# A change to a kernel

A Trainium2 kernel in raw Bass. Each change is traced through the code before it is run; then its result is given, and at the end why.

## The inputs

From the reference program:

~~~python
kernel_name = 'mk_macaron_d2_jaxref_r8_fcd4b0'
~~~

The reference program's inputs, by name, type and shape:

~~~text
L0_attn_x: float32 [16, 256, 128]
L0_attn_Wq: float32 [256, 128]
L0_attn_bq: float32 [256]
L0_attn_Wk: float32 [256, 128]
L0_attn_bk: float32 [256]
L0_attn_Wv: float32 [128, 128]
L0_attn_bv: float32 [128]
L0_attn_Wo: float32 [128, 128]
L0_attn_bo: float32 [128]
L0_attn_head_norm_w: float32 [16, 8]
L0_attn_lq1: float32 [16, 8]
L0_attn_lk1: float32 [16, 8]
L0_attn_lq2: float32 [16, 8]
L0_attn_lk2: float32 [16, 8]
L0_ffn_router_w: float32 [8, 128]
L0_ffn_experts_bias: float32 [8]
L0_ffn_w1: float32 [8, 128, 256]
L0_ffn_w3: float32 [8, 128, 256]
L0_ffn_w2: float32 [8, 256, 128]
L0_ffn_sw1: float32 [1, 128, 256]
L0_ffn_sw3: float32 [1, 128, 256]
L0_ffn_sw2: float32 [1, 256, 128]
L1_attn_q_w: float32 [128, 128]
L1_attn_k_w: float32 [128, 128]
L1_attn_v_w: float32 [128, 128]
L1_attn_o_w: float32 [128, 128]
L1_attn_cs_w1: float32 [32, 128]
L1_attn_cs_b1: float32 [32]
L1_attn_cs_w2: float32 [16, 32]
L1_attn_cs_b2: float32 [16]
L1_attn_decay_params: float32 [16, 8]
L1_ffn_ln_gamma: float32 [128]
L1_ffn_ln_beta: float32 [128]
L1_ffn_fc1_q: int32 [128, 512]
L1_ffn_fc1_scales: float32 [1, 512]
L1_ffn_fc1_bias: float32 [512]
L1_ffn_fc2_q: int32 [512, 128]
L1_ffn_fc2_scales: float32 [4, 128]
L1_ffn_fc2_bias: float32 [128]
~~~

## The kernel

This version passes the check below. Parts that the changes do not touch are left out, as marked.

~~~python
from contextlib import ExitStack
import numpy as np
import concourse.bass as bass
from concourse import mybir
F32 = mybir.dt.float32
F32R = mybir.dt.float32r
F16 = mybir.dt.float16
BF16 = mybir.dt.bfloat16
I32 = mybir.dt.int32
ALU = mybir.AluOpType
ACT = mybir.ActivationFunctionType
AX = mybir.AxisListType
P = 128
TG = 4
GN = TG * P
LN_EPS = 1e-5
REGION = 4096 + 256
PAD = 16
SLOT = 256
SLOTS = 39
# ... lines 21 to 27 stand in the diff
class Counted:
    def __init__(self, engine, sem):
        self.engine, self.sem, self.n = engine, sem, 0
# ... lines 31 to 35 left out
class Names:
# ... lines 37 to 43 left out
    def sem(self, name):
        sem = self.nc.alloc_semaphore(f"{self.prefix}_{name}")
        self.sems.append(sem)
        return sem
    def sb(self, name, shape, dt):
        return self.ctx.enter_context(self.nc.sbuf_tensor(f"{self.prefix}_{name}", shape, dt))
    def ps(self, name, shape, dt):
        return self.ctx.enter_context(self.nc.psum_tensor(f"{self.prefix}_{name}", shape, dt))
# ... lines 52 to 58 left out
        self.engine, self.sem, self.per_round = engine, sem, per_round
    def begin(self, g):
        self.g, self.k = g, 0
    def __call__(self, instruction, apart=None):
# ... lines 63 to 74 left out
        D, E = w["router_T"].shape
        NE, H = E + 1, w["w1"].shape[2]
        NC = H // P
        nm = Names(nc, ctx, "exp")
# ... lines 79 to 86 left out
        self.earlier = nm.sb("earlier", [P, P], F16)
# ... lines 88 to 101 left out
        self.before = nm.sb("before", [P, P], F32)
# ... lines 103 to 112 left out
        w, E = self.w, self.region.shape[1]
# ... lines 114 to 121 left out
def sorted_moe(nc, tag, x, ident, neghalf, made, ew, first_layer, fetched_here, x_in=None, later=None, deq=None, ahead=0, fetch=None, begin=None):
    w = ew.w
    E = ew.router_hi.shape[1]
    NE = E + 1
    H = ew.up_hi.shape[3]
    NC = H // P
    NT = x.shape[1] - TG
    NG = NT // TG
    TB = 2 * TG
    BATCHES = [(ahead, NG)] if ahead else [(0, 1), (1, 2)] + [(g, g + 2) for g in range(2, NG, 2)]
    assert ahead in (0, NG - 1)
    NB = len(BATCHES)
    J = SLOT // P
    XR, HR, YR = 8, 4, 4
# ... lines 136 to 144 stand in the diff
    items = halves[:lead]
    for s in range(SLOTS):
        items.append(("slot", s))
        if (s + 1) % apart == 0 and (s + 1) // apart <= between:
            items += halves[lead + (s + 1) // apart - 1:][:1]
# ... lines 150 to 155 stand in the diff
        kind, n = items[i]
        if kind == "slot":
            return n + 1 if n + 1 < SLOTS else None
        return 0 if i + 1 == at["slot", 0] else None
# ... lines 160 to 171 left out
    with ExitStack() as ctx:
        nm = Names(nc, ctx, tag)
        if first_layer:
# ... lines 175 to 211 left out
        before = nm.sb("before", [P, E], F32)
# ... lines 213 to 223 left out
        expert_tab = nm.sb("expert_tab", [P, SLOTS], I32)
        own_region = nm.sb("own_region", [P, SLOTS], F32)
        place = nm.sb("place", [P, 2, J], F32)
        dest = nm.sb("dest", [P, SLOTS, J], I32)
        xg = nm.sb("xg", [P, XR, J, ROW], F16)
        xgT = nm.sb("xgT", [P, 2, 2, SLOT], F16)
# ... lines 230 to 233 left out
        y_sb = nm.sb("y_sb", [P, YR, J, P], F32)
        if fetched_here:
            yg = fetch.yg if fetch else nm.sb("yg", [P, YG, TG, 2, P], F32)
        if deq:
            w1 = nm.sb("w1", list(deq.hi1.shape), F32)
            w1g = nm.sb("w1g", list(deq.hi1.shape), F32)
        t_ps = nm.ps("t_ps", [P, 2, 2 * GN], F16)
        g_ps = nm.ps("g_ps", [P, 2, 512], F32)
        u_ps = nm.ps("u_ps", [P, 2, 512], F32)
        o_ps = nm.ps("o_ps", [P, 2, 512], F32)
# ... lines 244 to 250 stand in the diff
        up_split = nm.sem("up_split")
        last_up_split = nm.sem("last_up_split")
        down_hi_done = nm.sem("down_hi_done")
# ... lines 254 to 268 left out
        rows_ready = nm.sem("rows_ready")
        scattered = nm.sem("scattered")
        scattered_first = nm.sem("scattered_first")
        gap_ready = nm.sem("gap_ready")
        tgap_ready = nm.sem("tgap_ready")
        tables_ready = nm.sem("tables_ready")
# ... lines 275 to 298 left out
        s_hi = nm.sem("s_hi")
        s_lo = nm.sem("s_lo")
        s_done = nm.sem("s_done")
# ... lines 302 to 309 stand in the diff
            if begin:
                begin.load(sp)
            if first_layer:
                for e in [E] + list(range(E)):
                    w1, w3 = (w["sw1"][0], w["sw3"][0]) if e == E else (w["w1"][e], w["w3"][e])
                    sp.dma_start(up[:, e, 0, :], w1).then_inc(up_in[e], 16)
                    sp.dma_start(up[:, e, 1, :], w3).then_inc(up_in[e], 16)
                sp.dma_start(down[:, 0:E], w["w2"].rearrange("e (c p) d -> p e c d", p=P)).then_inc(down_in, 16)
                sp.dma_start(down[:, E], w["sw2"][0].rearrange("(c p) d -> p c d", p=P)).then_inc(down_in, 16)
            if later:
                later.load(sp)
            if first_layer:
                sp.wait_ge(zeroed, 2)
                spare = ew.xs[E * REGION:E * REGION + P * PAD]
                sp.dma_start(spare.rearrange("(p r) d -> p (r d)", p=P), ew.zeros[:]).then_inc(spare_in, 16)
            def fetch_rows(s):
                row = sp.value_load(row_tab[0:1, s:s + 1], min_val=0, max_val=E * REGION + P * PAD - SLOT)
# ... lines 327 to 330 left out
                sp.dma_start(xg[:, s % XR], ew.xs[bass.ds(row, SLOT)].rearrange("(j p) d -> p j d", p=P)).then_inc(row_in[s % XR], 16)
            def store_rows(s):
                sp.wait_ge(y_ready, s + 1)
                sp.dma_start(ew.y_slots[s * SLOT:(s + 1) * SLOT].rearrange("(j p) d -> p j d", p=P), y_sb[:, s % YR]).then_inc(y_stored[s % YR], 16)
            if first_layer:
                sp.wait_ge(scattered_first, 2 * FULL_GROUPS * TG * 16)
                sp.wait_ge(tables_ready, 1)
                n_stored = 0
                for s in range(SLOTS):
                    if s == FULL:
                        for n in range(n_stored, FULL - 5):
                            store_rows(n)
                        n_stored = FULL - 5
                        sp.wait_ge(scattered, (2 * (NG - FULL_GROUPS) * TG + 2) * 16)
                        sp.wait_ge(spare_in, 16)
                        sp.wait_ge(tables_ready, 2)
# ... lines 347 to 349 left out
                        n_stored += 1
                for n in range(n_stored, SLOTS):
                    store_rows(n)
# ... lines 353 to 361 stand in the diff
            if fetched_here:
                for t in range(TG):
                    sp.dma_start(yg[:, 0, t], ew.results[:, t]).then_inc(tile_in[t], 16)
# ... lines 365 to 372 left out
        def _(pool):
# ... lines 374 to 377 left out
            def scatter(g):
                if g >= ahead:
                    batch = next(b for b in range(NB) if BATCHES[b][0] <= g < BATCHES[b][1])
                    pool.wait_ge(rows_ready, batch + 1)
                    pool.wait_ge(xn_lo, g - ahead + 1)
                for t in range(g * TG, (g + 1) * TG):
                    for k in range(2):
# ... lines 385 to 391 stand in the diff
                    nc.gpsimd.tensor_tensor(ew.up_lo[:, e], up[:, e], ew.up_hi[:, e], ALU.subtract).then_inc(last_up_split, 1)
            def pads():
                pool.wait_ge(pads_ready, 1)
                for k, unit in enumerate((PAD, 1)):
                    nc.gpsimd.indirect_dma_start(
                        out=ew.xs.rearrange("(n r) d -> n (r d)", r=unit),
                        out_offset=bass.IndirectOffsetOnAxis(ap=pad_rows[:, k:k + 1], axis=0),
                        in_=ew.zeros[:, 0:unit * ROW], in_offset=None).then_inc(scattered, 16)
            def send(s):
                pool.wait_ge(dest_ready, s + 1)
                pool.wait_ge(y_ready, s + 1)
                for j in range(J):
# ... lines 404 to 406 left out
            if first_layer:
# ... lines 408 to 427 left out
        def _(a):
# ... lines 429 to 472 left out
            def keep_y(s):
                i = at["slot", s]
                a.wait_ge(y_in_psum, i + 1)
                if s >= YR:
                    a.wait_ge(y_stored[s % YR], 16 * (1 if first_layer else J) * (s // YR))
                nc.scalar.activation(y_sb[:, s % YR].rearrange("p j d -> p (j d)"), o_ps[:, i % 2, 0:J * P], ACT.Copy).then_inc(y_ready, 1)
# ... lines 479 to 522 left out
        def _(dve):
# ... lines 524 to 541 left out
            def low(g):
                dve.wait_ge(xn_hi, g - ahead + 1)
                rows_of = xh_of(g)
                nc.vector.tensor_tensor(rows_of[:, :, P:2 * P], xn[:, g % 2], rows_of[:, :, 0:P], ALU.subtract).then_inc(xn_lo, 1)
# ... lines 546 to 553 left out
            def route(b):
# ... lines 555 to 561 left out
                nc.vector.tensor_tensor(gap[:, tiles], top[:, 0, 0:n], top[:, 1, 0:n], ALU.subtract).then_inc(gap_ready, 1)
# ... lines 563 to 565 left out
            def place_rows(b):
# ... lines 567 to 571 left out
                with nc.allow_low_precision(reason="whole numbers below 2**24"):
                    nc.vector.tensor_reduce(rows[:, :, tiles], placed[:, :, 0:n], op=ALU.add, axis=AX.X).then_inc(rows_ready, 1)
# ... lines 574 to 589 left out
            def fill_tables(slots, part):
# ... lines 591 to 594 left out
                if part == 1:
                    with nc.allow_low_precision(reason="whole numbers below 2**24"):
                        nc.vector.tensor_reduce(expert_tab[:, slots], passed[:, 0:n], op=ALU.add, axis=AX.X)
# ... lines 598 to 601 left out
            def make_full_tables():
                nslots = NT * P // SLOT
                step(nc.vector.tensor_tensor(n_of[:], run[:], ew.region[:], ALU.subtract))
                step(nc.vector.tensor_tensor(filled[:], n_of[:].unsqueeze(2).broadcast_to([P, E, nslots]),
                                             ew.slot_row[:, 1:nslots + 1].unsqueeze(1).broadcast_to([P, E, nslots]), ALU.is_ge))
                step(nc.vector.tensor_reduce(slots_of[:], filled[:], op=ALU.add, axis=AX.X))
                step(nc.vector.tensor_scalar(slots_of[:], slots_of[:], float(SLOT), None, ALU.mult))
                nc.vector.tensor_scalar(jump[:], slots_of[:], -1.0, float(REGION), ALU.mult, ALU.add)
                step(nc.vector.tensor_tensor_scan(upto[:], all_one[:], slots_of[:], 0.0, ALU.mult, ALU.add))
                step(nc.vector.tensor_tensor(before[:], upto[:], slots_of[:], ALU.subtract))
                nc.vector.tensor_scalar(taken[:, 0:E], upto[:], float(FULL * SLOT), None, ALU.min)
# ... lines 613 to 620 stand in the diff
                rest_of = slice(FULL, SLOTS)
                if part == 0:
                    step(nc.vector.tensor_tensor(n_of[:], run[:], ew.region[:], ALU.subtract))
                    if FULL:
                        step(nc.vector.tensor_tensor(n_of[:], n_of[:], taken[:, 0:E], ALU.subtract))
                    step(nc.vector.tensor_tensor(filled[:], n_of[:].unsqueeze(2).broadcast_to([P, E, nslots]),
                                                 ew.slot_row[:, 0:nslots].unsqueeze(1).broadcast_to([P, E, nslots]), ALU.is_gt))
                if part == 1:
                    step(nc.vector.tensor_reduce(slots_of[:], filled[:], op=ALU.add, axis=AX.X))
                    step(nc.vector.tensor_scalar(slots_of[:], slots_of[:], float(SLOT), None, ALU.mult))
                    step(nc.vector.tensor_scalar(jump[:], slots_of[:], -1.0, float(REGION), ALU.mult, ALU.add))
                if part == 2:
                    if FULL:
                        step(nc.vector.tensor_tensor(jump[:], jump[:], taken[:, 1:E + 1], ALU.add))
                        step(nc.vector.tensor_tensor(jump[:], jump[:], taken[:, 0:E], ALU.subtract))
                    step(nc.vector.tensor_tensor_scan(upto[:], all_one[:], slots_of[:], 0.0, ALU.mult, ALU.add))
                if part in (3, 4, 5):
                    fill_tables(rest_of, part - 3)
# ... lines 639 to 646 stand in the diff
                    step(nc.vector.tensor_tensor(shift_a[:], before[:], ew.region[:], ALU.subtract))
                    nc.vector.tensor_copy(bounds[:, 0], ew.region[:])
                    step(nc.vector.tensor_tensor(bounds[:, 1], ew.region[:], taken[:, 0:E], ALU.add))
                if part == 1:
                    step(nc.vector.tensor_tensor(shift_b[:], upto[:], slots_of[:], ALU.subtract))
                    step(nc.vector.tensor_tensor(shift_b[:], shift_b[:], bounds[:, 1], ALU.subtract))
                    step(nc.vector.tensor_scalar(shift_b[:], shift_b[:], float(FULL * SLOT), None, ALU.add))
                if part == 2:
                    nc.vector.tensor_tensor(jumps[:, 1], shift_b[:], shift_a[:], ALU.subtract)
                    nc.vector.tensor_copy(jumps[:, 0, 0:1], shift_a[:, 0:1])
                    step(nc.vector.tensor_tensor(jumps[:, 0, 1:], shift_a[:, 1:], shift_b[:, 0:E - 1], ALU.subtract))
            def find_places(part):
                flat = rows[:].rearrange("p k t -> p (k t)")
                if part == 0:
                    step(nc.vector.tensor_tensor(beyond[:], flat.unsqueeze(2).broadcast_to([P, 2 * NT, 2 * E]),
                                                 bounds[:].rearrange("p k e -> p (k e)").unsqueeze(1).broadcast_to([P, 2 * NT, 2 * E]), ALU.is_ge))
                if part == 1:
                    step(nc.vector.tensor_tensor(beyond[:], beyond[:], jumps[:].rearrange("p k e -> p (k e)").unsqueeze(1).broadcast_to(
                        [P, 2 * NT, 2 * E]), ALU.mult))
# ... lines 666 to 672 left out
            def split_low(e, n):
                dve.wait_ge(up_hi_done, n + 1)
                nc.vector.tensor_tensor(ew.up_lo[:, e], up[:, e], ew.up_hi[:, e], ALU.subtract).then_inc(up_split, 1)
            def split_down(part):
# ... lines 677 to 681 left out
                nc.vector.tensor_tensor(ew.down_lo[:, part], down[:, part], ew.down_hi[:, part], ALU.subtract).then_inc(down_split, 1)
# ... lines 683 to 690 left out
            def shared_low(g):
                for c in range(NC):
# ... lines 693 to 695 left out
                        dve.wait_ge(s_done, (n - HR) // NC + 1)
                    nc.vector.tensor_tensor(h_lo[:, n % HR], h[:, c], h_hi[:, n % HR], ALU.subtract).then_inc(s_lo, 1)
            def shared_add(g):
# ... lines 699 to 730 stand in the diff
                    dve.wait_ge(u_ready, at["slot", s - 2] + 1)
                nc.vector.tensor_copy(xgT[:, s % 2].rearrange("p a n -> p (a n)"), t_ps[:, s % 2, 0:2 * SLOT]).then_inc(gT_ready, 1)
            def address(s):
                words = xg[:, s % XR, :, 2 * P:].bitcast(F32)
                step(nc.vector.scalar_tensor_tensor(place[:, s % 2], words[:, :, 0], own_region[:, s:s + 1], words[:, :, 1],
                                                    ALU.not_equal, ALU.add))
                nc.vector.tensor_tensor(dest[:, s], place[:, s % 2], ew.own_row[:, s], ALU.min).then_inc(dest_ready, 1)
            def item_low(i):
# ... lines 739 to 741 left out
                nc.vector.tensor_tensor(h_lo[:, i % HR], h[:, i % 2], h_hi[:, i % HR], ALU.subtract).then_inc(lo_ready, 1)
            def item_h(i):
                dve.wait_ge(act_ready, i + 1)
                dve.wait_ge(u_ready, i + 1)
                nc.vector.tensor_tensor(h[:, i % 2], act[:, i % 2], u_ps[:, i % 2], ALU.mult).then_inc(h_ready, 1)
            def item_add(i):
# ... lines 748 to 753 stand in the diff
                if s is not None:
                    keep_gT(s)
                    if not first_layer:
                        address(s)
                if i >= 1:
                    item_low(i - 1)
                if i >= 3 and items[i - 3][0] == "shared":
                    item_add(i - 3)
                item_h(i)
# ... lines 763 to 769 left out
            nc.vector.memset(either[:], 0.0)
            if first_layer:
                nc.vector.memset(ew.ones[:], 1.0)
# ... lines 773 to 779 stand in the diff
                place_rows(0)
                item(1)
# ... lines 782 to 791 stand in the diff
                shift_of(0)
                if first_layer:
                    dve.wait_ge(ew.consts_in, ew.CONSTS)
# ... lines 795 to 797 left out
            if first_layer:
# ... lines 799 to 805 left out
                nc.vector.tensor_tensor(ew.router_lo[:], ew.router[:], ew.router_hi[:], ALU.subtract).then_inc(router_split, 1)
# ... lines 807 to 812 left out
            order = [E] + list(range(E - POOL_SPLITS)) if first_layer else []
            for g in range(0 if ahead else NG + 3):
# ... lines 815 to 820 left out
                    route(b)
                    place_rows(b)
                if 0 <= g - 2 < NG:
# ... lines 824 to 829 stand in the diff
                    shared_add(g - 3)
                if g + 3 < NG:
                    shift_of(g + 3)
                if order and (g == 0 or g >= 3):
                    split_low(order.pop(0), max(g - 2, 0))
                if first_layer and g == 1:
                    split_down(slice(E, NE))
                if first_layer and g == NG + 1:
# ... lines 838 to 846 stand in the diff
                    make_tables(i - 4)
                if first_layer and 10 <= i <= 12:
                    prepare_places(i - 10)
                if first_layer and i in PLACES_AT:
                    find_places(PLACES_AT.index(i))
                item(i)
            item_low(NI - 1)
            for i in range(NI, NI + 3):
                if items[i - 3][0] == "shared":
# ... lines 856 to 858 left out
            dve.wait_ge(s_added, shared_upto(NI) if ahead else NG)
# ... lines 860 to 884 left out
        def _(pe):
# ... lines 886 to 894 left out
            def router_product(g):
                pe.wait_ge(xT_ready, g - ahead + 1)
                if g > ahead:
                    pe.wait_ge(rows_ready, sum(end <= g for _, end in BATCHES))
                for t in range(TG):
                    cols = slice(t * P, (t + 1) * P)
                    out = r_ps[:, g * TG + t]
                    parts = [(0, ew.router_hi), (0, ew.router_lo), (1, ew.router_hi)]
# ... lines 903 to 905 left out
            def ranks(b):
# ... lines 907 to 909 left out
                if b >= 2:
                    pe.wait_ge(rows_ready, b - 1)
# ... lines 912 to 917 left out
            def shared_up(g):
                for c in range(NC):
                    n = g * NC + c
                    for which, ps, done in ((0, g_ps, s_g), (1, u_ps, s_u)):
                        if n >= 2:
                            pe.wait_ge(s_act if which == 0 else s_h, n - 1)
                        cols = slice(c * P, (c + 1) * P)
# ... lines 925 to 927 left out
            def shared_down(g):
# ... lines 929 to 931 left out
                for t in range(TG):
                    n = 0
                    cols = slice(t * P, (t + 1) * P)
# ... lines 935 to 951 left out
            def expert_of(s):
                if FULL and s == FULL:
                    pe.wait_ge(tables_ready, 2)
# ... lines 955 to 970 left out
            def half_up(k):
                i = at["shared", k]
                g, rows_of = k * J // TG, slice(k * SLOT % GN, k * SLOT % GN + SLOT)
                for which, ps, done in ((0, g_ps, g_ready), (1, u_ps, u_ready)):
                    if i >= 2:
                        pe.wait_ge(act_ready if which == 0 else h_ready, i - 1)
                    for c in range(NC):
                        for n, (wt, part) in enumerate(((ew.up_hi, 0), (ew.up_hi, 1), (ew.up_lo, 0))):
                            last = nc.tensor.matmul(ps[:, i % 2, c * SLOT:(c + 1) * SLOT], wt[:, E, which, c * P:(c + 1) * P],
# ... lines 980 to 986 left out
                    else:
                        pe.wait_ge(s_added, shared_upto(i - 2))
            def half_down(k):
# ... lines 990 to 995 stand in the diff
                        cols = slice(c * SLOT + j * P, c * SLOT + (j + 1) * P)
                        for hp, wp in ((h_hi, ew.down_hi), (h_hi, ew.down_lo), (h_lo, ew.down_hi)):
                            last = nc.tensor.matmul(o_ps[:, i % 2, j * P:(j + 1) * P], hp[:, i % HR, cols], wp[:, E, c],
# ... lines 999 to 1001 left out
            def expert_down(s):
                e = experts.pop(s)
                i = at["slot", s]
                pe.wait_ge(lo_ready, i + 1)
                bank_read(i)
                for j in range(J):
                    n = 0
                    for c in range(NC):
                        cols = slice(c * SLOT + j * P, c * SLOT + (j + 1) * P)
                        for hp, wp in ((h_hi, ew.down_hi), (h_hi, ew.down_lo), (h_lo, ew.down_hi)):
                            rhs = wp[:, bass.ds(e, 1), c].rearrange("p a d -> p (a d)")
                            last = nc.tensor.matmul(o_ps[:, i % 2, j * P:(j + 1) * P], hp[:, i % HR, cols], rhs,
# ... lines 1014 to 1016 left out
            pe.wait_ge(router_split, 1) if first_layer else None
            if not ahead:
                transpose_x(0)
            for g in range(0 if ahead else NG + 3):
# ... lines 1021 to 1031 left out
                if 1 <= g <= NG:
                    if first_layer and g == 1:
                        pe.wait_ge(up_split, 1)
                    shared_up(g - 1)
            if first_layer:
# ... lines 1037 to 1045 left out
            def item_down(i):
                kind, n = items[i]
                if kind == "slot":
# ... lines 1049 to 1059 stand in the diff
                expert_of(0)
                transpose_rows(0)
            for i in range(NI):
                if ahead and i == 1:
# ... lines 1064 to 1076 stand in the diff
                if ahead and i == 2:
                    ranks(0)
                if i >= 2:
                    item_down(i - 2)
            item_down(NI - 2)
            item_down(NI - 1)
# ... lines 1083 to 1085 left out
        nm = Names(nc, ctx, "fetched")
# ... lines 1087 to 1090 left out
class DiffWeights:
    def __init__(self, nc, ctx, w):
        self.w = w
        nm = Names(nc, ctx, "later")
# ... lines 1095 to 1118 left out
class LastWeights:
    def __init__(self, nc, ctx, w):
# ... lines 1121 to 1123 left out
        nm = Names(nc, ctx, "last")
        self.q1 = nm.sb("q1", [P, F], I32)
        self.q2 = nm.sb("q2", [P, F // P, P], I32)
        self.s1 = nm.sb("s1", [P, F], F32)
        self.s2 = nm.sb("s2", [P, F // P, P], F32)
        self.cols = nm.sb("cols", [P, 2 + F // P], F32)
        self.bias2 = nm.sb("bias2", [P, P], F32)
# ... lines 1131 to 1136 left out
        self.ffn_in = nm.sem("ffn_in")
        self.lin_in = nm.sem("lin_in")
    def load(self, sp):
        w = self.w
        sp.dma_start(self.q1[:], w["fc1_q"]).then_inc(self.ffn_in, 16)
        sp.dma_start(self.s1[:], w["fc1_scales"].broadcast_to(self.s1.shape)).then_inc(self.ffn_in, 16)
        sp.dma_start(self.q2[:], w["fc2_q"].rearrange("(c p) d -> p c d", p=P)).then_inc(self.ffn_in, 16)
        sp.dma_start(self.s2[:], w["fc2_scales"].unsqueeze(0).broadcast_to(self.s2.shape)).then_inc(self.ffn_in, 16)
        sp.dma_start(self.cols[:], w["ffn1_cols"]).then_inc(self.ffn_in, 16)
        sp.dma_start(self.bias2[:], w["fc2_bias"].broadcast_to([P, P])).then_inc(self.ffn_in, 16)
# ... lines 1147 to 1153 left out
    FFN_LOADS, LIN_LOADS = 6 * 16, 7 * 16
# ... lines 1155 to 1157 left out
        nm = Names(nc, ctx, "deq")
        self.NC = F // P
        self.hi1 = nm.sb("fc1_hi", [P, F], F16)
        self.lo1 = nm.sb("fc1_lo", [P, F], F16)
        self.w2 = nm.sb("w2", [P, self.NC, P], F32)
        self.bias1 = nm.sb("bias1", [P, self.NC], F32)
        self.bias2 = later.bias2
        self.bias2_parts = nm.sb("bias2_parts", [P, P], BF16)
        self.share = nm.sb("share", [P, P], BF16)
        self.left = nm.sb("left", [P, 2, P], F32)
class NextNorm:
    def __init__(self, nc, ctx, tiles, done):
        nm = Names(nc, ctx, "next")
# ... lines 1171 to 1181 left out
def quantized_ffn(nc, tag, x, ident, neghalf, made, w, out_tiles=None, stored=None, ew=None, fetch=None, following=None):
    NC = w.NC
    NG = x.shape[1] // TG - 1
    with ExitStack() as ctx:
        nm = Names(nc, ctx, tag)
# ... lines 1187 to 1269 left out
        def _(a):
# ... lines 1271 to 1275 left out
            def silu(g, c):
# ... lines 1277 to 1279 left out
                nc.scalar.activation(y[:, g % 2, c], y_ps[:, c], ACT.Silu, bias=w.bias1[:, c:c + 1]).then_inc(y_ready, 1)
# ... lines 1281 to 1297 left out
        def _(dve):
# ... lines 1299 to 1339 left out
            def low(g):
                dve.wait_ge(hT_hi_ready, g + 1)
                nc.vector.tensor_tensor(hT_lo[:, g % 2], t_ps[:], hT_hi[:, g % 2], ALU.subtract).then_inc(hT_ready, 1)
# ... lines 1343 to 1407 left out
        def _(pe):
# ... lines 1409 to 1415 left out
            def up(g, c):
# ... lines 1417 to 1420 left out
                parts = [(w.hi1, hT_hi), (w.hi1, hT_lo), (w.lo1, hT_hi)]
# ... lines 1422 to 1424 left out
            def down(g):
# ... lines 1426 to 1431 left out
                for t in range(TG):
                    cols = slice(t * P, (t + 1) * P)
# ... lines 1434 to 1446 left out
def diff_attention(nc, tag, x, ident, neghalf, made, later, ew, routed):
# ... lines 1448 to 1450 left out
    S = 2 * P
# ... lines 1452 to 1461 left out
    KB = 64
# ... lines 1463 to 1478 left out
    with ExitStack() as ctx:
        nm = Names(nc, ctx, tag)
# ... lines 1481 to 1628 left out
        rows_ready = nm.sem("rows_ready")
        scattered = [nm.sem(f"scattered{i}") for i in range(2)]
# ... lines 1631 to 1664 left out
        def _(sp):
# ... lines 1666 to 1716 left out
            if routed:
                for i in range(2):
                    sp.wait_ge(scattered[i], len(range(i, routed - 1, 2)) * 2 * TG * 16)
        @block.gpsimd
        def _(pool):
# ... lines 1722 to 1769 left out
            def scatter(g, i):
                if i == 0:
                    pool.wait_ge(rows_ready, g + 1)
                    pool.wait_ge(n_lo, g + 1)
                t, k = divmod(i, 2)
                nc.gpsimd.indirect_dma_start(
                    out=ew.xs, out_offset=bass.IndirectOffsetOnAxis(ap=ew.rows[:, k, g * TG + t:g * TG + t + 1], axis=0),
                    in_=ew.xh[:, g % 2, t], in_offset=None).then_inc(scattered[g % 2], 16)
            def turn(A, B, C, D, par):
                norms, routes, places, sends = groups(D)
                for u in range(STEPS):
# ... lines 1781 to 1783 left out
                    if A is not None:
                        if u in (12, 13):
                            j = u - 12
                            pool.wait_ge(pack_hi, A * 4 + 1 + j)
                            nc.gpsimd.tensor_tensor(q_pack[:, j, :, HD:2 * HD], rot[:, j, 0:MAPS],
                                                    q_pack[:, j, :, 0:HD], ALU.subtract).then_inc(pack_lo_q, 1)
                        if u in (16, 17):
                            j = u - 16
                            pool.wait_ge(pack_hi, A * 4 + 3 + j)
                            nc.gpsimd.tensor_tensor(k_pack[:, j, :, 2 * HD:3 * HD], rot[:, j, MAPS:],
                                                    k_pack[:, j, :, 0:HD], ALU.subtract).then_inc(pack_lo_k, 1)
# ... lines 1795 to 1824 left out
        def _(a):
# ... lines 1826 to 1851 left out
            def turn(A, B, C, D, par):
                norms, routes, places, sends = groups(D)
                for u in range(STEPS):
# ... lines 1855 to 1869 left out
                    if norms is not None:
                        if u in NORMALISE_AT:
                            normalise(norms, NORMALISE_AT[u])
                        if u == 18:
                            a.wait_ge(n_xn_ready, len(NORMALISE_AT) * (norms + 1))
                            if norms >= 2:
                                a.wait_ge(scattered[norms % 2], norms // 2 * 2 * TG * 16)
# ... lines 1877 to 1936 left out
        def _(dve):
# ... lines 1938 to 1951 left out
            dve.wait_ge(later.diff_in, later.DIFF_LOADS)
            share = o[:, 0].rearrange("p h d -> p (h d)")
            nc.vector.memset(share, 1.0 / P).then_inc(share_ready, 1)
            def fold_bias():
# ... lines 1956 to 1963 left out
                nc.vector.tensor_tensor(wqkv_lo[:], folded, wqkv_hi[:], ALU.subtract).then_inc(prepared, 1)
# ... lines 1965 to 1970 left out
            def prepare_packs():
                nc.vector.tensor_copy(ident_h[:], ident[:]).then_inc(prepared, 1)
                dve.wait_ge(v_zeroed, 1)
                for rows, at in ((slice(0, KB), HD), (slice(KB, P), 3 * HD)):
                    nc.vector.memset(v[rows, :, :, :, at:at + 1].rearrange("p a b c d -> p (a b c) d"), 1.0).then_inc(packs_ready, 1)
# ... lines 1976 to 2036 left out
            def norm_part(g, u):
# ... lines 2038 to 2052 left out
                if u == 19:
                    dve.wait_ge(n_hi, g + 1)
                    nc.vector.tensor_copy(n_words[:, g % 2, :, 1], ew.pair_row[:, g * TG:(g + 1) * TG])
                    nc.vector.tensor_tensor(ew.xh[:, g % 2, :, P:2 * P], n_xn[:], ew.xh[:, g % 2, :, 0:P], ALU.subtract).then_inc(n_lo, 1)
# ... lines 2057 to 2094 left out
            def number_rows(g):
                own.settle()
                with nc.allow_low_precision(reason="whole numbers below 2**24"):
                    nc.vector.tensor_reduce(ew.rows[:, :, g * TG:(g + 1) * TG], placed[:], op=ALU.add, axis=AX.X).then_inc(rows_ready, 1)
# ... lines 2099 to 2145 left out
            def turn(A, B, C, D, par):
                norms, routes, places, sends = groups(D)
                for u in range(STEPS):
# ... lines 2149 to 2172 left out
                    if A is not None:
# ... lines 2174 to 2181 left out
                        if u == 3:
                            dve.wait_ge(xT_hi_ready, A + 1)
                            nc.vector.scalar_tensor_tensor(xT_lo[:], m_ps[:, 0, 0:S], 1.0, xT_hi[:],
                                                           ALU.add, ALU.subtract).then_inc(xT_ready, 1)
# ... lines 2186 to 2216 left out
        def _(pe):
# ... lines 2218 to 2238 left out
            def scores_T(C, e):
# ... lines 2240 to 2250 left out
                cols = out[:, 0:len(equal) * wd].rearrange("p (n q) -> p n q", q=wd)[:, :, 0:KB]
# ... lines 2252 to 2285 left out
            def router_product(g):
                pe.wait_ge(n_xT_ready, g + 1)
                for t in range(TG):
                    cols = slice(t * P, (t + 1) * P)
# ... lines 2290 to 2310 left out
            def turn(A, B, C, D, par):
                norms, routes, places, sends = groups(D)
                for u in range(STEPS):
# ... lines 2314 to 2351 left out
                    if u == 5 and D is not None:
# ... lines 2353 to 2366 left out
                        for j in range(2):
                            for c in range(4):
                                at = (c % 2) * S + j * P
# ... lines 2370 to 2454 left out
            pe.wait_ge(later.diff_in, later.DIFF_LOADS)
# ... lines 2456 to 2459 left out
def linear_attention(nc, tag, x, ident, neghalf, made, later, norm):
# ... lines 2461 to 2463 left out
    S = 2 * P
# ... lines 2465 to 2469 left out
    with ExitStack() as ctx:
        nm = Names(nc, ctx, tag)
# ... lines 2472 to 2495 left out
        o_ps = nm.ps("o_ps", [P, 2, GN], F32)
# ... lines 2497 to 2556 left out
        def _(a):
            a.wait_ge(later.lin_in, later.LIN_LOADS)
# ... lines 2559 to 2616 left out
        def _(dve):
# ... lines 2618 to 2639 left out
            def low(g, b):
                dve.wait_ge(xT_hi_ready, g + 1)
                nc.vector.tensor_tensor(xT_lo[:, b], tkq_ps[:], xT_hi[:, b], ALU.subtract).then_inc(xT_ready, 1)
# ... lines 2643 to 2649 left out
            dve.wait_ge(later.lin_in, later.LIN_LOADS)
# ... lines 2651 to 2680 left out
            def add_out(g, b):
                dve.wait_ge(y_used, (g + 1) * NF)
                xs = x[:, bass.ds(g * TG, TG)].rearrange("p t d -> p (t d)")
                nc.vector.tensor_tensor(xs, xs, o_ps[:, b], ALU.add).then_inc(x_added, 1)
# ... lines 2685 to 2784 left out
def build(nc, phases, x_d, const, ins, out_d):
    T = x_d.shape[0] * x_d.shape[1] // P
    NG = T // TG
    with ExitStack() as ctx:
        nm = Names(nc, ctx, "all")
# ... lines 2790 to 2796 left out
        later = DiffWeights(nc, ctx, ins)
# ... lines 2798 to 2819 left out
        last = LastWeights(nc, ctx, ins)
# ... lines 2821 to 2852 left out
    E = d["router_T"].shape[1]
# ... lines 2854 to 2891 left out
def program(nc, arrays, phases="abcdef"):
    ins = {k: nc.dram_tensor(f"in_{k}", v.shape, mybir.dt.from_np(v.dtype), kind="ExternalInput").ap()
# ... lines 2894 to 2904 left out
~~~

## The check

Each version is built for the chip and then run in the instruction-level simulator with its race detector on. The run must end, and the outputs must be finite and agree with the reference within bounds. A version can fail by a data race, a semaphore race, a deadlock, NaN or inf, wrong values, a read of memory that it has not written, or a refusal by the build. The simulator fills memory that was never written with NaN and refuses most reads of bytes that still belong to an earlier tile.

## Change 1, to the kernel above

~~~diff
--- before.py
+++ after.py
@@ -21,7 +21,7 @@
 ROW = 2 * P + 4
 NO_TOKEN = 1 << 20
 LAMBDA_INIT = 0.8 - 0.6
-LEAD = (10, 3, 9)
+LEAD = (7, 4, 8)
 ADDED = 1
 FULL_GROUPS = 6
 FETCH_RING = 4
@@ -136,9 +136,13 @@
     YG = 2 if first_layer else 4
     AHEAD = 4
     LAST = -3.0e38
-    FULL = -(-(2 * FULL_GROUPS * GN - E * (SLOT - 1)) // SLOT) if first_layer else 0
+    full_groups = ahead or FULL_GROUPS if first_layer or ahead else 0
+    FULL = max(0, -(-(2 * full_groups * GN - E * (SLOT - 1)) // SLOT))
     STORE_LAG = XR + 3
     PLACES_AT = (22, 24, 26)
+    TABLES_AT = 8
+    DEQUANTIZE_AT = 14
+    DEQUANTIZE_PARTS = 8
     POOL_SPLITS = 3
     halves = [("shared", k) for k in range(NT * P // SLOT if ahead else 0)]
     lead, between, apart = LEAD
@@ -150,6 +154,7 @@
     items += halves[lead + between:]
     NI = len(items)
     at = {item: i for i, item in enumerate(items)}
+    bias_item = at["shared", lead + 1] if halves else None
     def shared_upto(i):
         return sum(kind == "shared" for kind, _ in items[:i + 1])
     def next_slot(i):
@@ -244,7 +249,6 @@
         small = t_ps[:, 0].bitcast(F32) if ahead else o_ps[:, 1]
         r_ps = small[:, 0:NT * E].rearrange("p (t e) -> p t e", e=E)
         c_ps = small[:, NT * E:NT * E + 2 * (TB + 1) * E].rearrange("p (b t e) -> p b t e", b=2, e=E)
-        b_ps = small[:, 512 - 8:512]
         up_in = [nm.sem(f"up_in{e}") for e in range(NE)]
         down_in = nm.sem("down_in")
         up_hi_done = nm.sem("up_hi_done")
@@ -302,8 +306,6 @@
         s_added = nm.sem("s_added")
         w1_ready = nm.sem("w1_ready")
         deq_own = nm.sem("deq_own")
-        bias1_in_psum = nm.sem("bias1_in_psum")
-        bias1_ready = nm.sem("bias1_ready")
         block = ctx.enter_context(nc.Block())
         @block.sync
         def _(sp):
@@ -353,9 +355,13 @@
                 for i in range(YR):
                     sp.wait_ge(y_stored[i], 16 * len(range(i, SLOTS, YR)))
             else:
-                sp.wait_ge(scattered, (2 * (NT - max(ahead - 1, 0) * TG) + 2) * 16)
-                sp.wait_ge(tables_ready, 1)
+                if FULL:
+                    sp.wait_ge(scattered_first, 2 * TG * 16)
+                    sp.wait_ge(tables_ready, 1)
                 for s in range(SLOTS):
+                    if s == FULL:
+                        sp.wait_ge(scattered, (2 * (NT - ahead * TG) + 2) * 16)
+                        sp.wait_ge(tables_ready, 2 if FULL else 1)
                     fetch_rows(s)
                 for i in range(YR):
                     sp.wait_ge(y_stored[i], 16 * J * len(range(i, SLOTS, YR)))
@@ -385,7 +391,7 @@
                         nc.gpsimd.indirect_dma_start(
                             out=ew.xs, out_offset=bass.IndirectOffsetOnAxis(ap=rows[:, k, t:t + 1], axis=0),
                             in_=xh_of(g)[:, t - g * TG], in_offset=None).then_inc(
-                                scattered_first if first_layer and g < FULL_GROUPS else scattered, 16)
+                                scattered_first if g < full_groups else scattered, 16)
             def split_last():
                 pool.wait_ge(up_hi_done, NE)
                 for e in range(E - POOL_SPLITS, E):
@@ -613,8 +619,11 @@
                 step(nc.vector.tensor_scalar(before[:], before[:], float(FULL * SLOT), None, ALU.min))
                 nc.vector.memset(taken[:, E:], 0.0)
                 step(nc.vector.tensor_tensor(taken[:, 0:E], taken[:, 0:E], before[:], ALU.subtract))
+            def make_full_rows():
                 for part in range(3):
                     fill_tables(slice(0, FULL), part)
+                if not first_layer:
+                    step(nc.vector.tensor_scalar(own_region[:, 0:FULL], expert_tab[:, 0:FULL], float(REGION), None, ALU.mult))
                 nc.vector.tensor_copy(row_tab[:, 0:FULL], slot_at[:, 0:FULL]).then_inc(tables_ready, 1)
             def make_tables(part):
                 nslots = NT * P // SLOT
@@ -639,8 +648,8 @@
                 if part == 5:
                     if FULL:
                         step(nc.vector.tensor_scalar(slot_at[:, rest_of], slot_at[:, rest_of], taken[:, 0:1], None, ALU.add))
-                    else:
-                        step(nc.vector.tensor_scalar(own_region[:], expert_tab[:], float(REGION), None, ALU.mult))
+                    if not first_layer:
+                        step(nc.vector.tensor_scalar(own_region[:, rest_of], expert_tab[:, rest_of], float(REGION), None, ALU.mult))
                     nc.vector.tensor_copy(row_tab[:, rest_of], slot_at[:, rest_of]).then_inc(tables_ready, 1)
             def prepare_places(part):
                 if part == 0:
@@ -699,32 +708,36 @@
                 dve.wait_ge(s_done, g + 1)
                 xs = x[:, g * TG:(g + 1) * TG].rearrange("p t d -> p (t d)")
                 nc.vector.scalar_tensor_tensor(xs, o_ps[:, 0], 0.5, xs, ALU.mult, ALU.add).then_inc(s_added, 1)
-            def split_bias():
+            def dequantize(part):
+                q1, q2, s1, s2, cols = later.q1, later.q2, later.s1, later.s2, later.cols
                 of = [slice(32 * i, 32 * i + 32) for i in range(4)]
-                parts = deq.bias2_parts
-                nc.vector.memset(deq.share[0:96], 1.0 / 32)
-                nc.vector.memset(deq.share[of[3]], 0.0)
-                step(nc.vector.tensor_copy(parts[:], later.bias2[:]))
-                step(nc.vector.tensor_tensor(deq.left[:, 0], later.bias2[:], parts[:], ALU.subtract))
-                step(nc.vector.tensor_copy(parts[of[1]], deq.left[of[1], 0]))
-                step(nc.vector.tensor_copy(parts[of[2]], deq.left[of[2], 0]))
-                step(nc.vector.tensor_tensor(deq.left[of[2], 1], deq.left[of[2], 0], parts[of[2]], ALU.subtract))
-                step(nc.vector.tensor_copy(parts[of[2]], deq.left[of[2], 1]))
-            def dequantize():
-                q1, q2, s1, s2, cols = later.q1, later.q2, later.s1, later.s2, later.cols
-                dve.wait_ge(later.ffn_in, later.FFN_LOADS)
-                nc.vector.scalar_tensor_tensor(w1[:], q1[:], -128.0, s1[:], ALU.add, ALU.mult).then_inc(w1_ready, 1)
-                dve.wait_ge(w1_ready, 1)
-                nc.vector.tensor_scalar(w1g[:], w1[:], cols[:, 0:1], None, ALU.mult).then_inc(deq_own, 1)
-                nc.vector.scalar_tensor_tensor(deq.w2[:], q2[:], -128.0, s2[:], ALU.add, ALU.mult)
-                dve.wait_ge(deq_own, 1)
-                nc.vector.tensor_copy(deq.hi1[:], w1g[:]).then_inc(deq_own, 1)
-                split_bias()
-                nc.vector.tensor_scalar(later.bias2[:], later.bias2[:], 0.25, None, ALU.mult)
-                dve.wait_ge(bias1_in_psum, 1)
-                nc.vector.tensor_tensor(deq.bias1[:], b_ps[:, 0:deq.NC], cols[:, 2:2 + deq.NC], ALU.add).then_inc(bias1_ready, 1)
-                dve.wait_ge(deq_own, 2)
-                nc.vector.tensor_tensor(deq.lo1[:], w1g[:], deq.hi1[:], ALU.subtract)
+                bias_parts = deq.bias2_parts
+                if part == 0:
+                    dve.wait_ge(later.ffn_in, later.FFN_LOADS)
+                    nc.vector.scalar_tensor_tensor(w1[:], q1[:], -128.0, s1[:], ALU.add, ALU.mult).then_inc(w1_ready, 1)
+                if part == 1:
+                    dve.wait_ge(w1_ready, 1)
+                    nc.vector.tensor_scalar(w1g[:], w1[:], cols[:, 0:1], None, ALU.mult).then_inc(deq_own, 1)
+                if part == 2:
+                    nc.vector.scalar_tensor_tensor(deq.w2[:], q2[:], -128.0, s2[:], ALU.add, ALU.mult)
+                if part == 3:
+                    dve.wait_ge(deq_own, 1)
+                    nc.vector.tensor_copy(deq.hi1[:], w1g[:]).then_inc(deq_own, 1)
+                if part == 4:
+                    nc.vector.memset(deq.share[0:96], 1.0 / 32)
+                    nc.vector.memset(deq.share[of[3]], 0.0)
+                    step(nc.vector.tensor_copy(bias_parts[:], later.bias2[:]))
+                    step(nc.vector.tensor_tensor(deq.left[:, 0], later.bias2[:], bias_parts[:], ALU.subtract))
+                if part == 5:
+                    step(nc.vector.tensor_copy(bias_parts[of[1]], deq.left[of[1], 0]))
+                    step(nc.vector.tensor_copy(bias_parts[of[2]], deq.left[of[2], 0]))
+                    step(nc.vector.tensor_tensor(deq.left[of[2], 1], deq.left[of[2], 0], bias_parts[of[2]], ALU.subtract))
+                if part == 6:
+                    step(nc.vector.tensor_copy(bias_parts[of[2]], deq.left[of[2], 1]))
+                    nc.vector.tensor_scalar(later.bias2[:], later.bias2[:], 0.25, None, ALU.mult)
+                if part == 7:
+                    dve.wait_ge(deq_own, 2)
+                    nc.vector.tensor_tensor(deq.lo1[:], w1g[:], deq.hi1[:], ALU.subtract)
             def keep_gT(s):
                 dve.wait_ge(gT_in_psum, s + 1)
                 if s >= 2:
@@ -748,6 +761,8 @@
                 k = items[i][1]
                 dve.wait_ge(y_in_psum, i + 1)
                 xs = x[:, k * J:(k + 1) * J].rearrange("p t d -> p (t d)")
+                if deq and i == bias_item:
+                    nc.vector.tensor_tensor(deq.bias1[:], o_ps[:, i % 2, J * P:J * P + deq.NC], later.cols[:, 2:2 + deq.NC], ALU.add)
                 nc.vector.scalar_tensor_tensor(xs, o_ps[:, i % 2, 0:J * P], 0.5, xs, ALU.mult, ALU.add).then_inc(s_added, 1)
             def item(i):
                 s = next_slot(i)
@@ -773,7 +788,9 @@
             if ahead:
                 words = xh_of(ahead)[:, :, 2 * P:].bitcast(F32)
                 nc.vector.tensor_copy(words[:, :, 1], ew.pair_row[:, ahead * TG:])
+                make_full_tables()
                 shift_of(ahead)
+                make_full_rows()
                 low(ahead)
                 item(0)
                 route(0)
@@ -782,10 +799,6 @@
                 item(2)
                 for part in range(3):
                     make_pads(part)
-                item(3)
-                item(4)
-                for part in range(6):
-                    make_tables(part)
             else:
                 statistics(0)
                 statistics(1)
@@ -824,6 +837,7 @@
                     shared_low(g - 2)
                 if FULL and g == FULL_GROUPS - 1:
                     make_full_tables()
+                    make_full_rows()
                 for n in ahead_at(g):
                     statistics(n)
                 if g >= 3:
@@ -838,9 +852,11 @@
                     split_down(slice(0, E))
             if not ahead:
                 keep_gT(0)
-            for i in range(5 if ahead else 0, NI):
-                if deq and i == LEAD[0] - 2:
-                    dequantize()
+            for i in range(3 if ahead else 0, NI):
+                if ahead and 0 <= i - TABLES_AT < 6:
+                    make_tables(i - TABLES_AT)
+                if deq and 0 <= i - DEQUANTIZE_AT < DEQUANTIZE_PARTS:
+                    dequantize(i - DEQUANTIZE_AT)
                 if first_layer and 1 <= i <= 3:
                     make_pads(i - 1)
                 if first_layer and 4 <= i <= 9:
@@ -990,6 +1006,10 @@
                 i = at["shared", k]
                 pe.wait_ge(lo_ready, i + 1)
                 bank_read(i)
+                if deq and i == bias_item:
+                    pe.wait_ge(w1_ready, 1)
+                    for c in range(deq.NC):
+                        nc.tensor.matmul(o_ps[:, i % 2, J * P + c:J * P + c + 1], w1[:, c * P:(c + 1) * P], later.cols[:, 1:2], start=True, stop=True)
                 for j in range(J):
                     n = 0
                     for c in range(NC):
@@ -1049,11 +1069,6 @@
                     expert_down(n)
                 else:
                     half_down(n)
-            def bias_product():
-                pe.wait_ge(w1_ready, 1)
-                for c in range(deq.NC):
-                    last = nc.tensor.matmul(b_ps[:, c:c + 1], w1[:, c * P:(c + 1) * P], later.cols[:, 1:2], start=True, stop=True)
-                last.then_inc(bias1_in_psum, 1)
             if not ahead:
                 pe.wait_ge(s_added, NG)
                 pe.wait_ge(tables_ready, 1)
@@ -1064,13 +1079,11 @@
                     transpose_x(ahead)
                 if ahead and i == 2:
                     router_product(ahead)
-                if deq and i == LEAD[0] - 2:
-                    bias_product()
                 s = next_slot(i)
                 if s is not None:
                     if s == 0:
                         pe.wait_ge(tables_ready, 1)
-                        pe.wait_ge(bias1_ready, 1)
+                        pe.wait_ge(rows_ready, 1)
                         expert_of(0)
                     transpose_rows(s)
                 item_up(i)
~~~

### Trace

1. Inventory of the hunks.
- `LEAD` becomes (7, 4, 8).
- `FULL` is computed for the `ahead` call too. New constants are `TABLES_AT`, `DEQUANTIZE_AT` and `DEQUANTIZE_PARTS`.
- `bias_item` is added. `b_ps`, `bias1_in_psum` and `bias1_ready` go.
- Sync waits on `scattered_first` and `tables_ready` 1, then on `scattered` and `tables_ready` 2 at `s == FULL`.
- Scatter selects its semaphore by `g < full_groups`.
- `make_full_rows` is split off and fills `own_region[:, 0:FULL]`. Part 5 of `make_tables` fills the rest.
- `dequantize` is cut into eight parts. `item_add` reads bias columns of `o_ps`.
- The Vector start order and the item loop change.
- `half_down` gets the bias matmuls and `bias_product` goes. PE waits `rows_ready` in place of `bias1_ready`.

2. Sizes. `SLOTS = 39` and REGION 4096+256 fit E = 8 and NT = 32, which gives NG = 8, `ahead` = 7, J = 2 and 16 halves. In the first layer `(ahead or FULL_GROUPS)` is 6, so FULL = ceil((6144-2040)/256) = 17, the old value. In the ahead call it is ceil((7168-2040)/256) = 21. Seven groups give at least 5128 rows in whole slots, which is more than 20 slots, so at least 21 full slots exist.

3. Item order. Halves 0..6 are items 0..6, and slots 0..7 are items 7..14. Half 7 is item 15, slots 8..15 are items 16..23, and half 8 is item 24. Half 9 follows slot 23 and half 10 follows slot 31. Slots 32..38 come next, then halves 11..15. NI = 55, and every half occurs once. The final `s_added` wait is for 16, which matches.

4. Do the scatter counts agree? The old wait was (2*(32-24)+2)*16, meaning groups 6 and 7 plus two pads. Group 6 is below 7 and raises `scattered_first` by 8*16 = 128, and the wait is `2 * TG * 16` = 128. Group 7 and the pads give (8+2)*16 = 160, and the new wait is (2*(32-28)+2)*16 = 160. Groups 0..5 are awaited in full at the end of the attention block by `range(i, routed - 1, 2)`, given the old total. All waits ask for full multiples of 16.

5. Can a full slot be read while group 7 or the pads write DRAM? A full slot holds only rows already numbered, since `filled` uses `is_ge` on `slot_row[:, 1:nslots + 1]`. Group 7 receives numbers from `run` upward, and the pads start after the end. The rows are disjoint.

6. Does `make_full_tables` see the right `run`? In the ahead call it stands before `route(0)` and `place_rows(0)`. `run` then holds groups 0..6, because `scatter(6)` has no wait of its own and `place_rows(0)` continues from the same counts. The initialisation of `run` and `all_one` is in left-out lines. `all_one` was also read by `make_tables` part 2. `shift_of(ahead)` between the two halves is a norm step, and its body is not printed.

7. The rest tables. Part 0 subtracts `taken`. Part 2 adds `taken[1:E+1]-taken[0:E]`, with column E set to zero by `memset(taken[:, E:], 0.0)`. Part 5 adds `taken[:, 0:1]`. Over all experts the sum telescopes to nothing, so unused slots still start at E*REGION. At most seven are unused, with top offset 6*256 = 1536, under the 2048-256 limit. Rest slots number 18. `taken` is a multiple of 256, so slot edges stay where they were and the pads still cover the tail.

8. `own_region`. For slots 0..20 it comes from `expert_tab[:, 0:FULL]` inside a `step`, before `row_tab` raises `tables_ready`. Columns 21..38 come in part 5 at i = 13. `address(s)` first needs column 21 well after item 13, because item 12 handles s = 6. PE and SP read columns of `expert_tab` and `row_tab` below 21 while Vector writes the others, and both stop at `tables_ready` 2 for s = 21. No overlapping bytes.

9. Deadlock? SP needs `tables_ready` 1 (given before item 0) and group 6 (`scatter(6)` has no wait of its own). Vector at i = 6 needs slot 0 fetched, which is available. Vector reaches i = 13 needing only slots up to 7. `scattered` needs `rows_ready`, `xn_lo` and `pads_ready`, all produced before item 3. No cycle appears. Moving items 3 and 4 into the loop keeps their order.

10. `small` lies in `t_ps[:, 0]`, and `transpose_rows(0)` overwrites that bank at i = 6. Formerly `tables_ready` and `bias1_ready` covered every reader. Now `tables_ready` 1 precedes routing and covers nothing, so `pe.wait_ge(rows_ready, 1)` must carry it. Does Vector read `c_ps` after that increment? The lines after the reduce are left out. `ranks` reuses a `c_ps` half after `rows_ready, b - 1`, and `router_product` rewrites the same bank after `rows_ready`. That signal already stands for "bank read". PE completes its own writes in program order, as the Trainium skill's TensorE page states for matmuls. Closed as far as printed lines go.

11. The bias product. `bias_item` = 24, with bank 24 % 2 = 0 and columns 256..256+NC. `bank_read(24)` waits for the reader of item 22. `w1_ready` is raised at Vector i = 14, while PE reaches this item's down at i = 26. Could the later `start=True` matmuls at columns 0..255 destroy the columns? The Trainium skill's PSUM page says `first_mm` clears bits over the bank and leaves unwritten data alone. Each bias column is a closed single matmul, so nothing accumulates there later.

12. Its reader. `item_add(24)` waits `y_in_psum` 25, carried by the last matmul, behind the bias ones in order. It reads one PSUM operand and `later.cols` from SBUF, which is legal. The next instruction carries `s_added`, and Vector is a strict FIFO, so PE's `bank_read(26)` comes after both reads. `bias1` is consumed in a later block.

13. Dequantize parts at i = 14..21. Part 0 waits the loads. Part 1 waits `w1_ready` and part 3 waits `deq_own` 1. Part 7 waits 2, raised by parts 1 and 3. `later.bias2` is scaled in part 6, after its reads in part 4 behind steps. Part 5 reads `deq.left` after its step. All eight run before NI. The PE matmul only reads `w1`, which nothing rewrites.

14. Removed names. The printed code has no remaining use of `b_ps`, `bias1_ready` or `split_bias`. In `sorted_moe`, `w1` is rebound only inside the sync function, so PE sees the buffer. `bias_item` is None only without halves.

15. Weighing. No fault was met. The riskiest new access is `transpose_rows(0)` into the bank that held the ranks, closed by `pe.wait_ge(rows_ready, 1)`. What remains uncertain is left-out code around `run` and `place_rows`. The forecast is a pass.

Verdict before the run: it passes the check (chance of passing: 80 in 100).

### Result

The version passed the check. It also gave the right result on a Trainium2 chip.

## Why change 1 passed

A near version failed with a data race:

~~~text
PsumBankConflict: PSUM bank conflict (core 0): PE WRITE(moe1_t_ps) and the earlier DVE READ(moe1_t_ps) both use PSUM bank 0, partitions 0-31, and nothing orders them: the earlier instruction is DVE instruction #1575 and engine PE is only synchronized with DVE instructions through #1572.
Prior Instruction I-20337 : DVE TensorCopy wait:S[moe1_u_ready]>=17 out=[dt.float16@moe1_xgT_set:[[1024, 128], [1, 512]]] in=[dt.float16@moe1_t_ps_set:[[2048, 128], [1, 512]]]  update:S[moe1_gT_ready]++1
[cut]
~~~

From that version to this one (the hunks that bear on the fault; one other is left out):

~~~diff
--- before.py
+++ after.py
@@ -155,4 +155,5 @@
     NI = len(items)
     at = {item: i for i, item in enumerate(items)}
+    bias_item = at["shared", lead + 1] if halves else None
     def shared_upto(i):
         return sum(kind == "shared" for kind, _ in items[:i + 1])
@@ -249,5 +250,4 @@
         r_ps = small[:, 0:NT * E].rearrange("p (t e) -> p t e", e=E)
         c_ps = small[:, NT * E:NT * E + 2 * (TB + 1) * E].rearrange("p (b t e) -> p b t e", b=2, e=E)
-        b_ps = small[:, 512 - 8:512]
         up_in = [nm.sem(f"up_in{e}") for e in range(NE)]
         down_in = nm.sem("down_in")
@@ -738,6 +736,4 @@
                     step(nc.vector.tensor_copy(bias_parts[of[2]], deq.left[of[2], 1]))
                     nc.vector.tensor_scalar(later.bias2[:], later.bias2[:], 0.25, None, ALU.mult)
-                    dve.wait_ge(bias1_in_psum, 1)
-                    nc.vector.tensor_tensor(deq.bias1[:], b_ps[:, 0:deq.NC], cols[:, 2:2 + deq.NC], ALU.add).then_inc(bias1_ready, 1)
                 if part == 7:
                     dve.wait_ge(deq_own, 2)
@@ -766,4 +762,6 @@
                 dve.wait_ge(y_in_psum, i + 1)
                 xs = x[:, k * J:(k + 1) * J].rearrange("p t d -> p (t d)")
+                if deq and i == bias_item:
+                    nc.vector.tensor_tensor(deq.bias1[:], o_ps[:, i % 2, J * P:J * P + deq.NC], later.cols[:, 2:2 + deq.NC], ALU.add)
                 nc.vector.scalar_tensor_tensor(xs, o_ps[:, i % 2, 0:J * P], 0.5, xs, ALU.mult, ALU.add).then_inc(s_added, 1)
             def item(i):
@@ -1009,4 +1007,8 @@
                 pe.wait_ge(lo_ready, i + 1)
                 bank_read(i)
+                if deq and i == bias_item:
+                    pe.wait_ge(w1_ready, 1)
+                    for c in range(deq.NC):
+                        nc.tensor.matmul(o_ps[:, i % 2, J * P + c:J * P + c + 1], w1[:, c * P:(c + 1) * P], later.cols[:, 1:2], start=True, stop=True)
                 for j in range(J):
                     n = 0
@@ -1068,9 +1070,4 @@
                 else:
                     half_down(n)
-            def bias_product():
-                pe.wait_ge(w1_ready, 1)
-                for c in range(deq.NC):
-                    last = nc.tensor.matmul(b_ps[:, c:c + 1], w1[:, c * P:(c + 1) * P], later.cols[:, 1:2], start=True, stop=True)
-                last.then_inc(bias1_in_psum, 1)
             if not ahead:
                 pe.wait_ge(s_added, NG)
@@ -1083,6 +1080,4 @@
                 if ahead and i == 2:
                     router_product(ahead)
-                if deq and i == DEQUANTIZE_AT + 4:
-                    bias_product()
                 s = next_slot(i)
                 if s is not None:
~~~

The easiest place to break was the PSUM bank that receives the bias product. The near version wrote it to `b_ps`, part of `small`, which is `t_ps[:, 0]` in this call. It did so at `i == DEQUANTIZE_AT + 4`, item 18. Item 17 is slot 9, so PE had just transposed slot 10 into `t_ps[:, s % 2]`, bank 0. `keep_gT(10)` reads it behind `at["slot", s - 2] + 1` = 17, exactly the `moe1_u_ready]>=17` of the message. `bias_product` waited only for `w1_ready`, so nothing ordered its write after that read; the message says PE was synchronized only through #1572, the read being #1575. Disjoint columns do not help: the PSUM page puts the conflict per bank and quadrant, reads included.

This version writes columns from `J * P` = 256 of `o_ps[:, i % 2]`, at item 24, after `bank_read(i)`. `item_add` reads them behind `dve.wait_ge(y_in_psum, i + 1)`, before the instruction carrying `s_added`, which `pe.wait_ge(s_added, shared_upto(i - 2))` awaits before the bank's next use. Later `start=True` matmuls clear bits, not data.

The other reuse, `transpose_rows(0)` over the routing results, has `pe.wait_ge(rows_ready, 1)` in front of it, but printed waits already order it. `half_up` of item 5 waits for `h_ready` 4, which Vector raises in `item(3)`, after `place_rows(0)`. No run without the `rows_ready` wait is shown.

The trace in hindsight. The forecast was right. Step 10 is false in one point: it says that `pe.wait_ge(rows_ready, 1)` must carry the order. PE reaches `transpose_rows(0)` at item 6 only after the `h_ready` wait of item 5, which already puts it behind `place_rows(0)`, so that wait is a second guard. Step 15 repeats the point. The conclusion that the access is ordered stands. Steps 11 and 12 decided it: they closed the bias columns at item 24 in `o_ps` bank 0, the place the near version got wrong. Recounted: FULL is 17 and 21, NI is 55, the waits are 128 and 160. Step 15 ranked `transpose_rows(0)` as riskiest, while the demonstrated hazard was the bias product's bank. Step 6 rested on left-out lines for `run` and `all_one`, step 10 on the unseen `place_rows` body, step 11 on the unseen head of `bank_read`. The pass settles these for the simulator; the chip's right result is a separate observation.

To carry over. When a small matmul is moved in a software pipeline, list every reader of its whole PSUM bank at the new item, not just its columns, and find the wait that puts each before the write.
